# A change to a kernel

A Trainium2 kernel in raw Bass. Each change is traced through the code before it is run; then its result is given, and at the end why.

## The inputs

From the reference program:

~~~python
kernel_name = 'mk_vit_tower_d1_tok_img768_r4_67b490'
~~~

The reference program's inputs, by name, type and shape:

~~~text
x: float32 [64, 3, 128, 128]
L0_tok_conv_w: float32 [192, 3, 16, 16]
L0_tok_conv_b: float32 [192]
L0_tok_wq: float32 [192, 192]
L0_tok_bq: float32 [192]
L0_tok_wk: float32 [192, 192]
L0_tok_bk: float32 [192]
L0_tok_wv: float32 [192, 192]
L0_tok_bv: float32 [192]
L0_tok_wo: float32 [192, 192]
L0_tok_bo: float32 [192]
L0_attn_ln_gamma: float32 [192]
L0_attn_ln_beta: float32 [192]
L0_attn_uv_W: float32 [192, 896]
L0_attn_uv_b: float32 [896]
L0_attn_gamma_qk: float32 [2, 128]
L0_attn_beta_qk: float32 [2, 128]
L0_attn_w_rel: float32 [255]
L0_attn_o_W: float32 [384, 192]
L0_attn_o_b: float32 [192]
L0_ffn_Wr: float32 [8, 192]
L0_ffn_W1: float32 [8, 768, 192]
L0_ffn_b1: float32 [8, 768]
L0_ffn_W2: float32 [8, 192, 768]
L0_ffn_b2: float32 [8, 192]
L0_ffn_sW1: float32 [768, 192]
L0_ffn_sb1: float32 [768]
L0_ffn_sW2: float32 [192, 768]
L0_ffn_sb2: float32 [192]
~~~

## The kernel

This version passes the check below. Parts that the changes do not touch are left out, as marked.

~~~python
import math
from contextlib import ExitStack
import concourse.bass as bass
from concourse import mybir
F32 = mybir.dt.float32
F32R = mybir.dt.float32r
I32 = mybir.dt.int32
U32 = mybir.dt.uint32
ALU = mybir.AluOpType
ACT = mybir.ActivationFunctionType
AX = mybir.AxisListType
P = 128
B, CH, IMG, PATCH = 64, 3, 128, 16
EMB, HEADS = 192, 12
# ... lines 15 to 19 left out
G = T // GT
SUB = GT // P
# ... lines 22 to 30 left out
HID = 4 * EMB
HK = HID // P
SLOT = 2 * P
SLOTS = (T * TOPK) // SLOT + NE - 1
# ... lines 35 to 39 left out
HT, HS = GT // 2, SUB // 2
# ... lines 41 to 44 left out
HALVES = 2 * G
HP = HK // 2
MIXED = 6
def declare(nc):
    shapes = dict(
# ... lines 50 to 52 left out
        b_gau=[1, EMB], w_route=[P, 2, NE], w1=[NE, P, 3, HID], w2=[P, NE, HK, EMB], b2=[1, NE * EMB],
        ws1=[P, 3, HID], ws2=[P, HK, EMB], bs2=[1, EMB], consts=[P, 2 * P + 2 * NE + SLOTS + 2],
# ... lines 55 to 58 left out
    d["out"] = nc.dram_tensor("out", [T + SLOT, EMB], F32, kind="ExternalOutput").ap()
    d["x3t"] = nc.dram_tensor("x3t", [G, P, 2, GT], F32, kind="Internal").ap()
    d["h2"] = nc.dram_tensor("h2_of_groups", [G, P, SUB, EMB], F32, kind="Internal").ap()
    d["slot_rows"] = nc.dram_tensor("slot_rows", [NE * REGION + SLOT, ROW], F32, kind="Internal").ap()
    return d
def least(eng, sem, n):
    if not isinstance(n, int) or n > 0:
# ... lines 66 to 68 left out
class Floor:
    def __init__(self, nc, at):
        self.nc, self.at = nc, at
    def __call__(self, name, shape, dt=F32):
        t = self.nc.alloc_sbuf_tensor_at(name, shape, dt, offset=self.at)
        self.at += -(-4 * math.prod(shape[1:]) // 32) * 32
        return t
# ... lines 76 to 103 left out
        psum = whole.enter_context(nc.psum_tensor("psum", [P, 8, 512], F32))
        tower(nc, d, whole, psum)
def tower(nc, d, scope, psum):
    def sem(name):
        return scope.enter_context(nc.semaphore(name))
    kept = Floor(nc, -(-nc.sbuf_base // 32) * 32)
    w2_flat = kept("w2_sb", [P, NT * ROW + KP * GT])
    w2 = w2_flat[:, 0:NE * HK * EMB].rearrange("p (e c n) -> p e c n", c=HK, n=EMB)
# ... lines 112 to 135 left out
    ones_at = kept.at
    rope = kept("rope_sb", [P, 2, L])
    conv_at = kept.at
# ... lines 139 to 142 left out
    qkv_at = kept.at
    w_qkv = Packed(kept, "w_qkv", 3 * EMB)
    tok = Packed(kept, "tok", GT)
    qk_at = kept.at
# ... lines 147 to 150 left out
    softmax_at = kept.at
# ... lines 152 to 156 left out
    att_end = kept.at
# ... lines 158 to 161 left out
    uv_end = kept.at
# ... lines 163 to 172 left out
    base = kept("base", [P, 2, GT])
    rope_1 = kept("rope_1", [P, 2, GT])
    rope_2 = kept("rope_2", [P, 2, GT])
    qk_t = kept("qk_t", [P, 2, GT])
    v_nat = kept("v_nat", [P, SUB, E_GAU])
    biased = kept("biased", [P, SUB, P])
    gated = kept("gated", [P, EC, GT])
    h2 = kept("h2", [P, SUB, EMB])
    x3 = kept("x3", [P, SUB, EMB])
    x3_t = gated[:, 0:2]
    end_at = kept.at
    ones = Floor(nc, ones_at)("ones", [P, P])
    after_conv = Floor(nc, conv_at)
    ws1 = Packed(after_conv, "ws1", HID)
    xs_t = Packed(after_conv, "xs_t", HT)
    y_slot_at = after_conv.at
    x3_in = after_conv("x3_in", [P, 2, HT])
    out_rows = after_conv("out_rows", [P, 2, HS, EMB])
    y_slot = Floor(nc, y_slot_at)("y_slot", [P, 2, 2, EMB])
    assert after_conv.at <= qkv_at
    after_qkv = Floor(nc, qkv_at)
# ... lines 194 to 200 stand in the diff
    gate = after_qkv("gate", [P, 3, NT])
    meta = after_qkv("meta", [P, SLOTS + 1, 2, 2])
    past = after_qkv("past", [1, SLOTS + 1, NE])
    slot_expert_f = after_qkv("slot_expert_f", [1, SLOTS + 1])
    slot_expert = after_qkv("slot_expert", [1, SLOTS + 1], I32)
    slot_row_f = after_qkv("slot_row_f", [1, SLOTS + 1])
    slot_row = after_qkv("slot_row", [1, SLOTS + 1], I32)
    padded_i = after_qkv("padded_i", [1, NE], I32)
    padded = after_qkv("padded", [1, NE])
    ends = after_qkv("ends", [1, 2, NE])
    jump = after_qkv("jump", [1, NE])
    tokens = after_qkv("tokens", [P, 2], U32)
    assert after_qkv.at <= qk_at
    after_scores = Floor(nc, qk_at)
    ws2_hi = after_scores("ws2_hi", [P, HK, EMB], F32R)
    ws2_lo = after_scores("ws2_lo", [P, HK, EMB], F32R)
    b2_at = after_scores.at
    b2 = after_scores("b2_sb", [P, NE, EMB])
    ws2_raw = Floor(nc, b2_at)("ws2_raw", [P, HK, EMB])
    x_slot_at = after_scores.at
    chosen = after_scores("chosen", [P, TOPK, BT, NE])
# ... lines 222 to 224 left out
    x_slot = Floor(nc, x_slot_at)("x_slot", [P, 2, 2, ROW])
# ... lines 226 to 229 left out
    assert after_scores.at <= softmax_at
    after_softmax = Floor(nc, softmax_at)
    w1_raw = [[after_softmax(f"w1_raw{i}", [P, HID])[:] for i in range(3)], ws1_raw]
    w1_at = after_softmax.at
    w1 = after_softmax("w1", [P, NE * 4 * HID], F32R)
    assert w1_at + 16 * HID <= att_end and w1_at + 3 * 16 * HID <= uv_end and after_softmax.at <= end_at
# ... lines 236 to 239 left out
    def hs_bank(n):
        return (2, 3)[n % 2] if n < HP * MIXED else (2, 3, 6, 7)[n % 4]
    def ys_bank(m):
        return (0, 1)[m % 2] if m < HS * MIXED else (0, 1, 5)[m % 3]
# ... lines 244 to 247 left out
    def h_pair(b):
        return psum[:, (2, 3, 6)[b], :]
# ... lines 250 to 258 left out
    att_turned, proj_done = sem("att_turned"), sem("proj_done")
# ... lines 260 to 274 left out
    biased_ready, kern_ready, gated_ready = sem("biased_ready"), sem("kern_ready"), sem("gated_ready")
    h2_ready, var2_ready, coef2_ready, x3_ready, x3_t_ready = sem("h2_ready"), sem("var2_ready"), sem("coef2_ready"), sem("x3_ready"), sem("x3_t_ready")
    logits_read, coef2_step = sem("logits_read"), sem("coef2_step")
    dve_passed, pe_passed = sem("dve_passed"), sem("pe_passed")
    h2_kept, x3_kept, x3_t_kept = sem("h2_kept"), sem("x3_kept"), sem("x3_t_kept")
    x3t_in, b2_in, w2_in, h2_loaded = sem("x3t_in"), sem("b2_in"), sem("w2_in"), [sem("h2_loaded0"), sem("h2_loaded1")]
    shared_hi, shared_lo, one_rows_copied, bias_scaled = sem("shared_hi"), sem("shared_lo"), sem("one_rows_copied"), sem("bias_scaled")
    x_hi, x_lo, hs_done, hs_hi_ready, hs_lo_ready = sem("x_hi"), sem("x_lo"), sem("hs_done"), sem("hs_hi_ready"), sem("hs_lo_ready")
    ys_done, h2_plus, shared_ready, out_stored = sem("ys_done"), sem("h2_plus"), sem("shared_ready"), sem("out_stored")
    ones_ready, mask_ready, ranks_done, route_step = sem("ones_ready"), sem("mask_ready"), sem("ranks_done"), sem("route_step")
    ranks_read = sem("ranks_read")
    gates_ready = sem("gates_ready")
    gap_ready, gap_exp, table_ready = sem("gap_ready"), sem("gap_exp"), sem("table_ready")
    rows_ready, gate_set, base_set = sem("rows_ready"), sem("gate_set"), sem("base_set")
    sent = [[sem(f"sent{q}_{k}") for k in range(TOPK)] for q in range(len(PARTS))]
    meta_ready = sem("meta_ready")
    x_slot_in = [sem("x_slot_in0"), sem("x_slot_in1")]
    x_turned, x_t_hi, x_t_lo = sem("x_turned"), sem("x_t_hi"), sem("x_t_lo")
    w1_in, w1_hi, w1_lo = [sem("w1_in0"), sem("w1_in1")], sem("w1_hi"), sem("w1_lo")
    w1_by_act, w1_by_dve = sem("w1_by_act"), sem("w1_by_dve")
    h_done, h_by_act, h_by_dve = sem("h_done"), sem("h_by_act"), sem("h_by_dve")
    y_done, y_plain_ready, y_ready = sem("y_done"), sem("y_plain_ready"), sem("y_ready")
# ... lines 297 to 304 stand in the diff
    w_conv_raw = probs[:].rearrange("p s a h k -> p (s a h k)")[:, 0:KP * EMB].rearrange("p (c n) -> p c n", n=EMB)
    patch_weights = [(w_conv_raw, d["w_conv"]), (b_conv, d["b_conv"])]
    qkv_weights = [(t, d["w_qkv"][:, i]) for i, t in enumerate(qkv_raw)]
    weights = [(t, d["w_uv"][:, i]) for i, t in enumerate(uv_raw)]
    weights += [
        (head_mask, d["head_mask"]),
        (w_o, d["w_o"]), (gamma, d["ln_gamma"]), (beta, d["ln_beta"]),
        (qk_gain, d["qk_gain"]), (qk_shift, d["qk_shift"]), (rope, d["rope"]), (rel_bias, d["rel_bias"]),
        (w_gau, d["w_gau"]), (w_route, d["w_route"]), (consts, d["consts"]),
    ]
    N_WEIGHTS = len(weights) + 1
    ALL_WEIGHTS = 16 * N_WEIGHTS
    N_FOLDS = 13
    N_CONST = 11
    def steady(eng, first, both):
        first(0)
        with eng.Fori(1, G - 1) as g:
            both(g)
    def cut(j):
        return slice(P, EMB) if j else slice(0, P)
    def images(t):
# ... lines 326 to 351 left out
    def _(sp):
        for tile, src in patch_weights:
            sp.dma_start(tile[:], src).then_inc(patch_weights_in, 16)
        for i, loaded in enumerate(first_patches_in):
# ... lines 356 to 380 left out
        sp.dma_start(d["slot_rows"][NE * REGION:, :].rearrange("(a p) w -> a (p w)", a=16),
                     d["pad_rows"][0:SLOT, :].rearrange("(a p) w -> a (p w)", a=16)).then_inc(pads_in, 16)
# ... lines 383 to 393 left out
        def load_x3(h):
            g, half = h // 2, h % 2
            sp.wait_ge(x3_t_kept, 32 * g + 32)
            t = slice(HT * half, HT * half + HT)
# ... lines 398 to 404 left out
        def store(h):
            sp.wait_ge(shared_ready, HS * h + HS)
            sp.dma_start(d["out"][HT * h:HT * h + HT, :].rearrange("(s p) e -> p s e", p=P), out_rows[:, h % 2]).then_inc(out_stored, 16)
        def load_w1(e):
            if EARLIER_RAW[e] >= 0:
                sp.wait_ge(w1_hi, 3 * EARLIER_RAW[e] + 3)
                sp.wait_ge(w1_lo, 2 * EARLIER_RAW[e] + 2)
            raw = w1_raw[RAW_OF[e]]
            for i, n in ((0, P), (1, P), (2, REST)):
                sp.dma_start(raw[i][0:n], d["w1"][e, 0:n, i, :]).then_inc(w1_in[RAW_OF[e]], 16)
        def load(s, par):
            row = sp.value_load(slot_row[0:1, bass.ds(s, 1)], min_val=0, max_val=NE * REGION)
            sp.dma_start(x_slot[:, par], d["slot_rows"][bass.ds(row, SLOT), :].rearrange("(j p) w -> p j w", p=P)).then_inc(x_slot_in[par], 16)
        sp.wait_ge(patches_split, KP * G)
        for i, t in enumerate(ws1_raw):
            sp.dma_start(t, d["ws1"][:, i]).then_inc(ws1_in, 16)
        store_h2(G - 3)
        sp.wait_ge(chunk_done, KP * G)
        load_x3(0)
        load_h2(0)
        sp.wait_ge(v_done, 2 * G)
        sp.dma_start(bs2[:], d["bs2"].broadcast_to([P, EMB])).then_inc(bs2_in, 16)
        store_x3(G - 3)
        sp.wait_ge(scores_done, SUB * G)
        sp.dma_start(ws2_raw[:], d["ws2"]).then_inc(ws2_in, 16)
        sp.wait_ge(shared_lo, 3)
        sp.dma_start(b2[:].rearrange("p e n -> p (e n)"), d["b2"].broadcast_to([P, NE * EMB])).then_inc(b2_in, 16)
        sp.wait_ge(proj_done, SUB * G)
        load_w1(0)
        load_w1(1)
        for h in range(HALVES):
            if h + 1 < HALVES:
                sp.wait_ge(x_hi, 3 * h + 3)
                sp.wait_ge(x_lo, 2 * h + 2)
                load_x3(h + 1)
            if h > 0:
                load_h2(h)
                store(h - 1)
            if h in W1_LOADS:
                load_w1(2 + W1_LOADS.index(h))
        for (a, b), part in zip(PARTS, sent):
            for k in range(TOPK):
                sp.wait_ge(part[k], 16 * (b - a))
        sp.wait_ge(table_ready, 1)
        load(0, 0)
        load(1, 1)
        store(HALVES - 1)
        with sp.Fori(0, (SLOTS - 1) // 2) as i:
            sp.wait_ge(x_turned, 2 * i + 1)
            sp.wait_ge(meta_ready, 2 * i + 1)
            load(2 * i + 2, 0)
            sp.wait_ge(x_turned, 2 * i + 2)
            sp.wait_ge(meta_ready, 2 * i + 2)
            load(2 * i + 3, 1)
        sp.wait_ge(out_stored, 16 * HALVES)
    @block.gpsimd
    def _(pool):
        cleared = [q_b[:], k_a[:], k_b[:], v_ones[:]]
        units = [att_t[HC:HC + 1, :, 0, :]]
        units += [v_ones[64 * i:64 * i + 64, :, :, i, HD::VH] for i in range(2)]
        for n, tile in enumerate(cleared + units):
            pool.memset(tile, 0.0 if n < len(cleared) else 1.0).then_inc(const_ready, 1)
            pool.wait_ge(const_ready, n + 1)
        for n, (tile, value) in enumerate(((minus_half, -0.5), (eps, EPS), (one, 1.0), (minus_one, -1.0))):
            pool.memset(tile[:], value).then_inc(const_ready, 1)
            pool.wait_ge(const_ready, len(cleared + units) + n + 1)
        for n, (of, value) in enumerate(((slice(TAIL, REST), 0.0), (slice(TAIL, TAIL + 1), 1.0), (slice(REST - 1, REST), 1.0))):
            pool.memset(biased[of], value).then_inc(rows_set, 1)
            pool.wait_ge(rows_set, n + 1)
        def coef1(g):
            pool.wait_ge(var1_ready, g + 1)
            if not isinstance(g, int) or g > 0:
# ... lines 477 to 538 left out
        for n, (tile, value) in enumerate(((ones[:], 1.0), (x3_in[TAIL:REST, 1, :], 0.0), (x3_in[TAIL:TAIL + 1, 1, :], 1.0),
# ... lines 540 to 575 left out
        pool.wait_ge(out_stored, 16 * HALVES)
        def take_meta(s, par, half):
            pool.wait_ge(x_slot_in[par], 16 * (half + 1))
            apart(pool, pool_passed)
            pool.tensor_copy(meta[:, bass.ds(s, 1)].rearrange("p a j w -> p (a j) w"), x_slot[:, par, :, EMB:ROW]).then_inc(meta_ready, 1)
        def add_rows(s, par, half):
            take_meta(s + 1, 1 - par, half + par)
# ... lines 583 to 597 left out
    def _(act):
        def round_patches(g, chunks=(0, KP)):
            least(act, patches_in, 16 * g)
            for c in range(*chunks):
                if isinstance(g, int) and g == 0:
# ... lines 603 to 639 left out
        def att_t_out(g, s):
            act.wait_ge(att_turned, SUB * g + s + 1)
            least(act, proj_done, SUB * g + s - 1)
# ... lines 643 to 645 left out
        def h1_out(g, s):
            act.wait_ge(proj_done, SUB * g + s + 1)
# ... lines 648 to 779 left out
        def x_hi_out(h):
            act.wait_ge(x3t_in, 32 * (h + 1))
            least(act, hs_done, HP * h)
            act.activation(xs_t.hi[:], x3_in[:, 0, :], ACT.Copy).then_inc(x_hi, 1)
            for part in (xs_t.both[0:TAIL], xs_t.rest[0:TAIL]):
                act.activation(part, x3_in[0:TAIL, 1, :], ACT.Copy).then_inc(x_hi, 1)
        def hs_hi_out(h, pairs=range(HP)):
            least(act, ys_done, HS * h)
            act.wait_ge(v_done, 2 * G)
            for b in pairs:
                n = HP * h + b
                act.wait_ge(hs_done, n + 1)
                act.activation(flat(hs_hi)[:, SLOT * 2 * b:SLOT * 2 * (b + 1)], psum[:, hs_bank(n), :], ACT.Relu).then_inc(hs_hi_ready, 1)
# ... lines 793 to 808 left out
        def last(g):
# ... lines 810 to 826 left out
            x_hi_out(0)
# ... lines 828 to 830 left out
            hs_hi_out(0, (0,))
            h1_out(g, 2)
            hs_hi_out(0, (1,))
            att_t_out(g, 3)
            h1_out(g, 3)
            hs_hi_out(0, (2,))
            x_hi_out(1)
# ... lines 838 to 840 left out
            hs_hi_out(1)
            x_hi_out(2)
# ... lines 843 to 850 left out
            hs_hi_out(2, (0,))
            store_x3_t(b)
            tanh_of(g, 3)
            hs_hi_out(2, (1,))
            tanh_of(g, 4)
            hs_hi_out(2, (2,))
            x_hi_out(3)
            residual(g)
            tanh_of(g, 5)
            tanh_of(g, 6)
            hs_hi_out(3, (0,))
            tanh_of(g, 7)
            hs_hi_out(3, (1,))
            tanh_of(g, 8)
            hs_hi_out(3, (2,))
            x_hi_out(4)
            w1_hi_out(0)
            hs_hi_out(4)
            x_hi_out(5)
            store_h2(g)
            x3_out(g)
            store_x3(g)
            hs_hi_out(5, (0,))
            x3_t_out(g, 0)
            hs_hi_out(5, (1,))
            x3_t_out(g, 1)
            store_x3_t(g)
# ... lines 878 to 887 stand in the diff
                    w1_hi_out(2 + W1_SPLITS.index(h))
        act.wait_ge(patch_weights_in, 32)
        act.activation(w_conv_hi[:], w_conv_raw, ACT.Copy).then_inc(w_conv_rounded, 1)
        round_patches(0)
        act.wait_ge(const_ready, N_CONST)
        act.wait_ge(qkv_in, 48)
        round_weights(act, w_qkv, qkv_raw, qkv_hi)
        act.wait_ge(rows_set, 3)
        for t in (tok, xn_t):
            act.activation(t.rest[TAIL:REST], biased[TAIL:REST].rearrange("p s n -> p (s n)"), ACT.Copy).then_inc(rows_copied, 1)
        conv_out(0, 0)
        conv_out(0, 1)
        act.wait_ge(weights_in, ALL_WEIGHTS)
        q_a_out(0)
        k_out(0)
        v_out(0, 0)
        v_out(0, 1)
        exp(0, 0)
        exp(0, 1)
        probs_t_out(0, 0)
        probs_t_out(0, 1)
        steady(act, front, both)
        last(G - 1)
        def x_t_out(s):
            act.wait_ge(x_turned, s + 1)
            least(act, h_done, HK // 2 * s)
            act.activation(xs_t.hi[:], psum[:, RANKS, 0:SLOT], ACT.Copy).then_inc(x_t_hi, 1)
            for part in (xs_t.both[0:TAIL], xs_t.rest[0:TAIL]):
                act.activation(part, psum[0:TAIL, RANKS, SLOT:2 * SLOT], ACT.Copy).then_inc(x_t_hi, 1)
# ... lines 917 to 923 stand in the diff
            for j in range(2):
                act.wait_ge(y_plain_ready, 2 * s + j + 1)
                act.activation(y_slot[:, j, 1, :], y_slot[:, j, 0, :], ACT.Copy, scale=meta[:, bass.ds(s, 1), j, 0]).then_inc(y_ready, 1)
        def w1_out(s):
            e = act.value_load(slot_expert[0:1, bass.ds(s, 1)], min_val=0, max_val=NE - 1)
            least(act, h_done, HK // 2 * s)
            for now, i in ((ws1.hi, 0), (ws1.both, 2)):
                act.activation(now[:], w1[:, bass.ds(4 * HID * e + HID * i, HID)], ACT.Copy).then_inc(w1_by_act, 1)
        def step(s, par, half):
            h_out(s, par, 0)
            w1_out(s + 1)
            x_t_out(s + 1)
            h_out(s, par, 2)
            y_out(s - 1)
        act.wait_ge(hs_done, HP * HALVES)
# ... lines 939 to 944 stand in the diff
        x_t_out(1)
        h_out(0, 0, 2)
        act.wait_ge(out_stored, 16 * HALVES)
        slots(act, step)
        y_out(SLOTS - 1)
    @block.tensor
    def _(pe):
        def mm(out, lhs, rhs, start, stop):
            return pe.matmul(out, lhs, rhs, start=start, stop=stop)
        def conv(g, chunks=(0, KP)):
            if chunks[0] == 0:
                least(pe, probs_t_act, SUB * g)
                least(pe, probs_t_dve, SUB * g)
            for c in range(*chunks):
                pe.wait_ge(patches_split, KP * g + c + 1)
                for j in range(2):
                    w_hi, w_lo = w_conv_hi[:, c, cut(j)], w_conv_lo[:, c, cut(j)]
                    x_hi, x_lo = patch_hi[:, c % RING, :], patch_lo[:, c % RING, :]
                    for i, (w, x) in enumerate(((w_hi, x_hi), (w_lo, x_hi), (w_hi, x_lo))):
                        m = mm(psum[0:(TAIL if j else P), j, :], w, x, c == 0 and i == 0, c == KP - 1 and i == 2)
                    if j == 0 and c == KP - 1:
# ... lines 966 to 970 left out
        def qk(g, m):
# ... lines 972 to 978 left out
            product(pe, psum[:, 2 + m, :], w_qkv.weights(slice(P * m, P * m + P)), tok.activations(slice(0, GT))).then_inc(qk_done, 1)
        def v(g, half):
            for s in range(2):
                t = P * (2 * half + s)
                m = product(pe, psum[:, half, EMB * s:EMB * s + EMB], tok.activations(slice(t, t + P)),
                            w_qkv.weights(slice(2 * EMB, 3 * EMB)))
            m.then_inc(v_done, 1)
        def scores(g, s):
# ... lines 987 to 993 left out
            for i in range(2):
                t = slice(P * s + L * i, P * s + L * i + L)
# ... lines 996 to 1022 left out
        def proj(g, s):
            pe.wait_ge(att_t_ready, SUB * g + s + 1)
            two(psum[:, 5, 2 * P:2 * P + EMB], lambda k, j: att_t[0:k, s % 2, j, :], lambda k, j: w_o[0:k, j, :]).then_inc(proj_done, 1)
# ... lines 1026 to 1036 left out
        def uv(g, k):
# ... lines 1038 to 1045 left out
            if k < 5:
                col = 2 * E_GAU + P * k if k < 2 else P * (k - 2)
                m = product(pe, psum[:, 6 + k % 2, :], w_uv.weights(slice(col, col + P)), xn_t.activations(slice(0, GT)))
            else:
                t = P * (k - 5)
                m = product(pe, psum[:, 6 + k % 2, 0:E_GAU], xn_t.activations(slice(t, t + P)), w_uv.weights(slice(E_GAU, 2 * E_GAU)))
            m.then_inc(uv_done, 1)
        def gqk(g):
            pe.wait_ge(rope_ready, g + 1)
            pe.wait_ge(silu_ready, 9 * g + 6)
            for s in range(SUB):
                t = slice(P * s, P * s + P)
                m = mm(psum[:, 7, t], qk_t[:, 1, t], qk_t[:, 0, t], True, True)
            m.then_inc(gqk_done, 1)
        def kv(g, c):
# ... lines 1061 to 1064 left out
            for s in range(SUB):
                t = slice(P * s, P * s + P)
# ... lines 1067 to 1077 left out
        def turn_x3(g, j, h1_count):
# ... lines 1079 to 1085 left out
            for s in range(SUB):
                t = slice(P * s, P * s + P)
# ... lines 1088 to 1187 left out
        def hs(h, pairs=range(HP)):
# ... lines 1189 to 1194 left out
            if h == MIXED:
# ... lines 1196 to 1198 left out
            for b in pairs:
                n = HP * h + b
                least(pe, hs_lo_ready, before(hs_bank, n))
                for i in range(2):
                    c = 2 * b + i
                    m = product(pe, psum[:, hs_bank(n), HT * i:HT * i + HT], ws1.weights(slice(P * c, P * c + P)), xs_t.activations(slice(0, HT)))
                m.then_inc(hs_done, 1)
        def ys(h, subtiles=range(HS)):
            if h == 0 and 0 in subtiles:
                pe.wait_ge(shared_hi, 4)
                pe.wait_ge(shared_lo, 3)
                pe.wait_ge(probs_t_act, SUB * G)
                pe.wait_ge(probs_t_dve, SUB * G)
            for s in subtiles:
                m = HS * h + s
                least(pe, shared_ready, before(ys_bank, m))
                if first_use(ys_bank, m) and ys_bank(m) == 5:
                    pe.wait_ge(logits_read, G)
                for c in range(HK):
                    if c % 2 == 0:
                        pe.wait_ge(hs_lo_ready, HP * h + c // 2 + 1)
                    for i, (h_part, w_part) in enumerate(((hs_hi, ws2_hi), (hs_hi, ws2_lo), (hs_lo, ws2_hi))):
                        mul = pe.matmul(psum[:, ys_bank(m), 0:EMB], h_part[:, c, P * s:P * s + P], w_part[:, c, :],
                                        start=(c == 0 and i == 0), stop=(c == HK - 1 and i == 2))
                mul.then_inc(ys_done, 1)
# ... lines 1224 to 1232 left out
        def last(g):
# ... lines 1234 to 1260 left out
            ys(0, (0,))
            turn_xn(g, 0)
            turn_xn(g, 1)
            ys(0, (1,))
# ... lines 1265 to 1267 left out
            ys(1, (0,))
            uv(g, 1)
            ys(1, (1,))
# ... lines 1271 to 1281 left out
            ys(2, (0,))
            gqk(g)
            ys(2, (1,))
# ... lines 1285 to 1287 left out
            hs(3, (1,))
            uv(g, 8)
            hs(3, (2,))
            kv(g, 0)
            ys(3, (0,))
            kv(g, 1)
            ys(3, (1,))
            kv(g, 2)
            hs(4)
            gau(g, 0, (0, 0))
            gau(g, 1, (0, 0))
            ys(4)
            hs(5, (0,))
            turn_x3(g, 0, SUB * g + SUB)
            hs(5, (1,))
            turn_x3(g, 1, 0)
            hs(5, (2,))
            ys(5, (0,))
            route(g, (0, 1))
            route(g, (2, 3))
            ys(5, (1,))
            for h in range(MIXED, HALVES):
# ... lines 1310 to 1316 stand in the diff
        pe.wait_ge(qkv_hi, 3)
        pe.wait_ge(qkv_lo, 3)
        pe.wait_ge(rows_copied, 2)
        for m in range(3):
            qk(0, m)
        v(0, 0)
        v(0, 1)
        scores(0, 0)
        scores(0, 1)
        pe.wait_ge(weights_in, ALL_WEIGHTS)
        pe.wait_ge(const_ready, N_CONST)
        for n in range(2):
            for j in range(2):
                k = TAIL if j else P
                m = mm(psum[0:REST, 6 + n, :], beta[0:k, j, :], uv_raw[j][0:k, 512 * n:512 * n + 512], j == 0, j == 1)
        m.then_inc(fold_done, 1)
        turn_probs(0, 0)
        turn_probs(0, 1)
        pv(0, 0)
        scores(0, 2)
        pv(0, 1)
        steady(pe, front, both)
        last(G - 1)
        def expert(s):
            return pe.value_load(slot_expert[0:1, bass.ds(s, 1)], min_val=0, max_val=NE - 1)
        def turn_x(s, par, half):
            pe.wait_ge(x_slot_in[par], 16 * (half + 1))
            least(pe, x_t_lo, 2 * s)
            for j in range(2):
                pe.transpose(psum[:, RANKS, P * j:P * j + P], x_slot[:, par, j, 0:P], ident)
                m = pe.transpose(psum[0:TAIL, RANKS, SLOT + P * j:SLOT + P * j + P], x_slot[:, par, j, P:EMB], ident)
            m.then_inc(x_turned, 1)
        def h(s):
            pe.wait_ge(w1_by_act, 2 * s + 2)
            pe.wait_ge(w1_by_dve, 2 * s + 2)
# ... lines 1352 to 1357 stand in the diff
                    m = product(pe, h_pair(b)[:, SLOT * i:SLOT * i + SLOT], ws1.weights(slice(P * c, P * c + P)), xs_t.activations(slice(0, SLOT)))
                m.then_inc(h_done, 1)
        def y(s, par, e):
            pe.wait_ge(h_by_act, 2 * s + 2)
            pe.wait_ge(h_by_dve, s + 1)
# ... lines 1363 to 1369 stand in the diff
            before = expert(s - 1)
            h(s)
            turn_x(s + 1, 1 - par, half + par)
# ... lines 1373 to 1381 stand in the diff
        slots(pe, step)
        y(SLOTS - 1, 0, expert(SLOTS - 1))
    @block.vector
    def _(dve):
        def fold(ins, n):
            ins.then_inc(fold_ready, 1)
            dve.wait_ge(fold_ready, n)
        def rotary_tables():
            dve.wait_ge(rows_copied, 2)
            for q in range(2):
                fold(dve.tensor_scalar(rope_tab[:, 0, q, :], rope[:, 0, :], qk_gain[:, q, 0:1], 0.5, ALU.mult, ALU.mult), 5 * q + 1)
                fold(dve.tensor_scalar(rope_tab[:, 1, q, :], rope[:, 1, :], qk_gain[:, q, 1:2], 0.5, ALU.mult, ALU.mult), 5 * q + 2)
                fold(dve.tensor_scalar(rope_tab[:, 2, q, :], rope[:, 0, :], qk_shift[:, q, 0:1], None, ALU.mult), 5 * q + 3)
                fold(dve.tensor_scalar(biased[:, q, 0:L], rope[:, 1, :], qk_shift[:, q, 1:2], None, ALU.mult), 5 * q + 4)
                fold(dve.tensor_tensor(rope_tab[:, 2, q, :], rope_tab[:, 2, q, :], biased[:, q, 0:L], ALU.add), 5 * q + 5)
        def fold_norm():
            dve.wait_ge(fold_done, 1)
            fold(dve.tensor_scalar(uv_raw[0], uv_raw[0], gamma[:, 0:1], None, ALU.mult), 11)
            fold(dve.tensor_scalar(uv_raw[1], uv_raw[1], gamma[:, 1:2], None, ALU.mult), 12)
            raw = uv_raw[2][0:REST].rearrange("p (a b) -> p a b", a=2)
            fold(dve.scalar_tensor_tensor(raw, raw, gamma[0:REST, 2:3], psum[0:REST, 6:8, :], ALU.mult, ALU.add), N_FOLDS)
# ... lines 1403 to 1438 left out
        def normalise(g, s):
# ... lines 1440 to 1442 left out
            for h in range(2):
                r = slice(64 * h, 64 * h + 64)
                dve.reciprocal(inv_sum[r, s % 2, :, :], o[r, :, :, VH * h + HD]).then_inc(inv_ready, 1)
            dve.wait_ge(inv_ready, 2 * (SUB * g + s + 1))
            for h in range(2):
                r = slice(64 * h, 64 * h + 64)
# ... lines 1449 to 1451 left out
        def moments1(g, s):
            dve.wait_ge(h1_ready, SUB * g + s + 1)
            if s == 0 and (not isinstance(g, int) or g > 0):
# ... lines 1455 to 1502 left out
        def h2_out(g, half):
# ... lines 1504 to 1506 left out
            s = slice(2 * half, 2 * half + 2)
# ... lines 1508 to 1609 left out
        def pick(batch, k):
            a, b = BATCHES[batch]
            n = b - a
            logits, at = logits_all[:, a:b], at_expert[:, 0:n]
# ... lines 1614 to 1619 left out
            link(dve.tensor_reduce(at, place[:, 0:n], AX.X, ALU.min))
            link(dve.tensor_tensor(chosen[:, k, 0:n], by_token(experts_iota, n), by_expert(at, n), ALU.is_equal))
# ... lines 1622 to 1638 left out
        def prefix(batch):
            n = BATCHES[batch][1] - BATCHES[batch][0]
            at, hop = 0, 1
            while hop < n:
                link(dve.tensor_tensor(running[:, 1 - at, hop:n], running[:, at, hop:n], running[:, at, 0:n - hop], ALU.add))
                link(dve.tensor_copy(running[:, 1 - at, 0:hop], running[:, at, 0:hop]))
                at, hop = 1 - at, 2 * hop
            return at
        def place_rows(batch, at):
            a, b = BATCHES[batch]
            n = b - a
            link(dve.tensor_tensor(place[:, 0:n], place[:, 0:n], running[:, at, 0:n], ALU.add))
            link(dve.tensor_tensor(place[:, 0:n], place[:, 0:n], by_token(counts[:, batch, :], n), ALU.add))
            link(dve.tensor_tensor(counts[:, batch + 1, :], counts[:, batch, :], running[:, at, n - 1, :], ALU.add))
            for k in range(TOPK):
                link(dve.tensor_tensor(running[:, 1 - at, 0:n], chosen[:, k, 0:n], place[:, 0:n], ALU.mult))
                link(dve.tensor_reduce(rows_f[:, k, a:b], running[:, 1 - at, 0:n], AX.X, ALU.add))
# ... lines 1656 to 1678 left out
        def x_lo_out(h):
            dve.wait_ge(x_hi, 3 * h + 3)
            least(dve, hs_done, HP * h)
            dve.tensor_tensor(xs_t.lo[:], x3_in[:, 0, :], xs_t.hi[:].bitcast(F32), ALU.subtract).then_inc(x_lo, 1)
            dve.tensor_tensor(xs_t.both[TAIL:P], x3_in[0:TAIL, 1, :], xs_t.both[0:TAIL].bitcast(F32), ALU.subtract).then_inc(x_lo, 1)
        def hs_lo_out(h, pairs=range(HP)):
            least(dve, ys_done, HS * h)
            for b in pairs:
                n, cols = HP * h + b, slice(SLOT * 2 * b, SLOT * 2 * (b + 1))
                dve.wait_ge(hs_hi_ready, n + 1)
                dve.scalar_tensor_tensor(flat(hs_lo)[:, cols], psum[:, hs_bank(n), :], 0.0, flat(hs_hi)[:, cols].bitcast(F32), ALU.max, ALU.subtract)\
                   .then_inc(hs_lo_ready, 1)
        def ys_out(h, subtiles=range(HS)):
            if 0 in subtiles:
                dve.wait_ge(h2_loaded[h % 2], 16 * (h // 2 + 1))
                dve.wait_ge(bias_scaled, 1)
                dve.tensor_tensor(out_rows[:, h % 2], out_rows[:, h % 2], bs2[:].unsqueeze(1).broadcast_to([P, HS, EMB]), ALU.add).then_inc(h2_plus, 1)
                dve.wait_ge(h2_plus, h + 1)
            for s in subtiles:
                m = HS * h + s
                dve.wait_ge(ys_done, m + 1)
                row = out_rows[:, h % 2, s, :]
                dve.scalar_tensor_tensor(row, psum[:, ys_bank(m), 0:EMB], 0.1 * TOPK, row, ALU.mult, ALU.add)\
                   .then_inc(shared_ready, 1)
        def w1_lo_out(e):
            dve.wait_ge(w1_hi, 3 * e + 1)
# ... lines 1705 to 1711 stand in the diff
            link(dve.tensor_single_scalar(padded_i[:], padded_i[:], -SLOT, ALU.bitwise_and))
            link(dve.tensor_copy(padded[:], padded_i[:]))
            link(dve.tensor_copy(ends[:, 0], padded[:]))
            last = 0
            for hop in (1, 2, 4):
                link(dve.tensor_tensor(ends[:, 1 - last, hop:], ends[:, last, hop:], ends[:, last, :NE - hop], ALU.add))
# ... lines 1718 to 1723 stand in the diff
            link(dve.tensor_scalar(slot_expert[:], slot_expert_f[:], float(NE - 1), None, ALU.min))
            link(dve.tensor_tensor(past[:], past[:], jump[:].unsqueeze(1).broadcast_to([1, SLOTS + 1, NE]), ALU.mult))
            link(dve.tensor_reduce(slot_row_f[:], past[:], AX.X, ALU.add))
            link(dve.tensor_tensor(slot_row_f[:], slot_row_f[:], slot_starts[head], ALU.add))
            dve.tensor_scalar(slot_row[:], slot_row_f[:], float(NE * REGION), None, ALU.min).then_inc(table_ready, 1)
        def last(g):
            b = g - 1
            normalise(g, 1)
            rope_out(b)
            silu(b, 5)
            shift(g, 3)
            kern_out(b)
            silu(b, 6)
            shared_weights(0)
            probs_t_out(g, 2)
            silu(b, 7)
            normalise(g, 2)
            shared_weights(1)
            probs_t_out(g, 3)
            x_lo_out(0)
            silu(b, 8)
            pick(0, 0)
            shared_weights(2)
            hs_lo_out(0, (0,))
            gate_out(b, 0)
            normalise(g, 3)
            hs_lo_out(0, (1,))
# ... lines 1751 to 1756 left out
            hs_lo_out(0, (2,))
            xn_out(g)
            x_lo_out(1)
# ... lines 1760 to 1764 left out
            ys_out(0)
            h2_out(b, 1)
            moments2(b, 16 * g)
            hs_lo_out(1)
            x_lo_out(2)
            silu(g, 0)
            at = prefix(0)
            silu(g, 1)
            place_rows(0, at)
            gates(0)
            ys_out(1)
            silu(g, 2)
            hs_lo_out(2, (0,))
            silu(g, 3)
            hs_lo_out(2, (1,))
# ... lines 1780 to 1782 left out
            hs_lo_out(2, (2,))
            x_lo_out(3)
            rope_out(g)
            silu(g, 5)
            ys_out(2, (0,))
            kern_out(g)
            ys_out(2, (1,))
            silu(g, 6)
            hs_lo_out(3, (0,))
            silu(g, 7)
            hs_lo_out(3, (1,))
            silu(g, 8)
            hs_lo_out(3, (2,))
            x_lo_out(4)
            gate_out(g, 0)
            ys_out(3, (0,))
            gate_out(g, 1)
            ys_out(3, (1,))
            gate_out(g, 2)
            hs_lo_out(4)
            x_lo_out(5)
            h2_out(g, 0)
            h2_out(g, 1)
            moments2(g, 16 * g + 8)
            w1_lo_out(0)
            ys_out(4)
            hs_lo_out(5)
            x_lo_out(6)
            logits_out(g)
            ys_out(5)
            w1_lo_out(1)
            pick(1, 0)
            pick(1, 1)
            hs_lo_out(6)
            x_lo_out(7)
            read_ranks(1)
            at = prefix(1)
            place_rows(1, at)
# ... lines 1821 to 1833 stand in the diff
        dve.tensor_tensor(w_conv_lo[:], w_conv_raw, w_conv_hi[:].bitcast(F32), ALU.subtract).then_inc(w_conv_split, 1)
        split_patches(0)
        dve.wait_ge(const_ready, N_CONST)
        rest_of_weights(dve, w_qkv, qkv_raw, qkv_hi, qkv_lo)
        tok_lo_out(0, 0)
        tok_lo_out(0, 1)
        dve.wait_ge(weights_in, ALL_WEIGHTS)
        rotary_tables()
        qk_out(0)
        shift(0, 0)
        shift(0, 1)
        probs_t_out(0, 0)
        probs_t_out(0, 1)
        normalise(0, 0)
        shift(0, 2)
        steady(dve, front, both)
        last(G - 1)
        def x_lo_of_slot(s):
            dve.wait_ge(x_t_hi, 3 * s + 3)
            least(dve, h_done, HK // 2 * s)
            dve.tensor_tensor(xs_t.lo[:], psum[:, RANKS, 0:SLOT], xs_t.hi[:].bitcast(F32), ALU.subtract).then_inc(x_t_lo, 1)
            dve.tensor_tensor(xs_t.both[TAIL:P], psum[0:TAIL, RANKS, SLOT:2 * SLOT], xs_t.both[0:TAIL].bitcast(F32), ALU.subtract).then_inc(x_t_lo, 1)
# ... lines 1856 to 1862 stand in the diff
                dve.wait_ge(y_done, 2 * s + j + 1)
                least(dve, y_ready, 2 * s + j - 1)
                dve.tensor_tensor(y_slot[:, j, 0, :], psum[:, j, 0:EMB],
                                  b2[:, bass.ds(e, 1), :].rearrange("p a n -> p (a n)"), ALU.add).then_inc(y_plain_ready, 1)
        def w1_out(s):
            e = dve.value_load(slot_expert[0:1, bass.ds(s, 1)], min_val=0, max_val=NE - 1)
            least(dve, h_done, HK // 2 * s)
            for now, i, n in ((ws1.lo, 1, P), (ws1.rest, 3, REST)):
                dve.tensor_copy(now[:], w1[0:n, bass.ds(4 * HID * e + HID * i, HID)]).then_inc(w1_by_dve, 1)
        def step(s, par, half):
            h_out(s, par)
            w1_out(s + 1)
            x_lo_of_slot(s + 1)
            y_out(s - 1)
        dve.wait_ge(table_ready, 1)
        dve.wait_ge(b2_in, 16)
# ... lines 1879 to 1888 stand in the diff
def lay_out(x):
    import numpy as np
    a = {k: np.asarray(v) for k, v in x.items()}
    def halves(w, bias=None):
        n = w.shape[1]
        t = np.zeros((HC + 1, 2, n), w.dtype)
        t[:HC] = w.reshape(2, HC, n).transpose(1, 0, 2)
        if bias is not None:
            t[HC, 0] = bias
        return t
    def packed(w, bias):
        t = np.zeros((P, 3, w.shape[1]), w.dtype)
        t[:, 0] = w[:P]
        t[:TAIL, 1] = t[TAIL:, 1] = t[:TAIL, 2] = w[P:]
        t[TAIL, 2] = t[REST - 1, 2] = bias
        return t
    def columns(v):
        return np.stack([v[:P], np.concatenate([v[P:], v[P:]])], 1)
    side = IMG // PATCH
    patches = a["x"].reshape(G, B // G, CH, side, PATCH, side, PATCH).transpose(0, 2, 4, 6, 1, 3, 5)
    patches = patches.reshape(G, KP, P, GT).transpose(0, 2, 1, 3)
# ... lines 1910 to 1941 left out
    consts = np.concatenate([
        np.eye(P), np.triu(np.ones((P, P)), 1), np.tile(np.arange(NE), (P, 1)), np.tile(REGION * np.arange(NE), (P, 1)),
        np.tile(SLOT * np.arange(SLOTS + 1), (P, 1)), np.where(np.arange(P) == TAIL, 0.0, -1.0)[:, None],
    ], 1)
    pad_rows = np.zeros((PIECE, ROW), np.float32)
    pad_rows[:, EMB + 1] = T + np.arange(PIECE) % SLOT
    token_ids = (np.arange(NT)[None, :] * P + np.arange(P)[:, None]).astype(np.float32)
    w1 = np.stack([packed(a["L0_ffn_W1"][e].T, a["L0_ffn_b1"][e]) for e in range(NE)])
    w2 = a["L0_ffn_W2"].transpose(0, 2, 1).reshape(NE, HK, P, EMB).transpose(2, 0, 1, 3)
    w = dict(
# ... lines 1952 to 1956 left out
        ws1=packed(a["L0_ffn_sW1"].T, a["L0_ffn_sb1"]), ws2=a["L0_ffn_sW2"].T.reshape(HK, P, EMB).transpose(1, 0, 2),
# ... lines 1958 to 1967 left out
~~~

## The check

Each version is built for the chip and then run in the instruction-level simulator with its race detector on. The run must end, and the outputs must be finite and agree with the reference within bounds. A version can fail by a data race, a semaphore race, a deadlock, NaN or inf, wrong values, a read of memory that it has not written, or a refusal by the build. The simulator fills memory that was never written with NaN and refuses most reads of bytes that still belong to an earlier tile.

## Change 1, to the kernel above

~~~diff
--- before.py
+++ after.py
@@ -194,7 +194,7 @@
     h_t_at = after_qkv.at
     hs_hi = after_qkv("hs_hi", [P, HK, HT], F32R)
     hs_lo = after_qkv("hs_lo", [P, HK, HT], F32R)
-    h_t = Floor(nc, h_t_at)("h_t", [P, 2, HK, SLOT])
+    h_t = [Floor(nc, at)(f"h_t{i}", [P, HK, SLOT]) for i, at in enumerate((softmax_at, h_t_at))]
     bs2 = after_qkv("bs2_sb", [P, EMB])
     rows_f = after_qkv("rows_f", [P, TOPK, NT])
     rows = after_qkv("rows", [P, TOPK, NT], U32)
@@ -297,8 +297,8 @@
     tokens_ready, added, pool_passed = sem("tokens_ready"), sem("added"), sem("pool_passed")
     RAW_OF = (0, 1, 0, 1, 0, 1, 0, 0)
     EARLIER_RAW = tuple(max((i for i in range(e) if RAW_OF[i] == RAW_OF[e]), default=-1) for e in range(NE))
-    W1_LOADS = (5, 6, 7, 8, 9, 11)
-    W1_SPLITS = (6, 7, 8, 9, 10, 12)
+    W1_LOADS = (5, 6, 7, 8, 9, 12)
+    W1_SPLITS = (6, 7, 8, 9, 10, 13)
     qkv_raw = [v_nat[:].rearrange("p s e -> p (s e)")[:, 3 * EMB * i:3 * EMB * i + 3 * EMB] for i in range(2)]
     qkv_raw.append(u_t[:].rearrange("p c t -> p (c t)")[:, 0:3 * EMB])
     uv_raw = [t[:].rearrange("p q t -> p (q t)") for t in (base, rope_1, rope_2)]
@@ -878,10 +878,9 @@
             hs_hi_out(5, (2,))
             x_hi_out(6)
             w1_hi_out(1)
-            for h in range(MIXED, HALVES):
+            for h in range(MIXED, HALVES - 1):
                 hs_hi_out(h)
-                if h + 1 < HALVES:
-                    x_hi_out(h + 1)
+                x_hi_out(h + 1)
                 if h == MIXED:
                     gate_exp(1)
                 if h in W1_SPLITS:
@@ -917,7 +916,7 @@
         def h_out(s, par, b):
             least(act, y_done, 2 * s - 2)
             act.wait_ge(h_done, HK // 2 * s + b + 1)
-            act.activation(h_t[:, par, 2 * b:2 * b + 2, :].rearrange("p c t -> p (c t)"), h_pair(b), ACT.Relu).then_inc(h_by_act, 1)
+            act.activation(h_t[par][:, 2 * b:2 * b + 2, :].rearrange("p c t -> p (c t)"), h_pair(b), ACT.Relu).then_inc(h_by_act, 1)
         def y_out(s):
             act.wait_ge(meta_ready, s + 1)
             least(act, added, 32 * s)
@@ -939,6 +938,7 @@
         act.wait_ge(table_ready, 1)
         w1_out(0)
         x_t_out(0)
+        hs_hi_out(HALVES - 1)
         act.wait_ge(w1_lo, 2 * NE)
         h_out(0, 0, 0)
         w1_out(1)
@@ -1310,7 +1310,7 @@
                 hs(h)
                 if h == MIXED:
                     rank(1)
-                if h + 1 < HALVES:
+                if h < HALVES - 2:
                     ys(h)
         pe.wait_ge(w_conv_split, 1)
         conv(0)
@@ -1352,6 +1352,8 @@
             pe.wait_ge(x_t_hi, 3 * s + 3)
             pe.wait_ge(x_t_lo, 2 * s + 2)
             for b in range(HK // 2):
+                if isinstance(s, int) and s == 0:
+                    pe.wait_ge(hs_lo_ready, HP * HALVES - HP + b)
                 least(pe, *((h_by_dve, s) if b == 1 else (h_by_act, 2 * s - 1 + b // 2)))
                 for i in range(2):
                     c = 2 * b + i
@@ -1363,7 +1365,7 @@
             for j in range(2):
                 least(pe, y_plain_ready, 2 * s + j - 1)
                 for c in range(HK):
-                    m = pe.matmul(psum[:, j, 0:EMB], h_t[:, par, c, P * j:P * j + P],
+                    m = pe.matmul(psum[:, j, 0:EMB], h_t[par][:, c, P * j:P * j + P],
                                   w2[:, bass.ds(e, 1), c, :].rearrange("p a n -> p (a n)"), start=(c == 0), stop=(c == HK - 1))
                 m.then_inc(y_done, 1)
         def step(s, par, half):
@@ -1373,9 +1375,10 @@
             y(s - 1, 1 - par, before)
         pe.wait_ge(ranks_read, len(BATCHES))
         turn_x(0, 0, 0)
-        ys(HALVES - 1)
+        ys(HALVES - 2)
         h(0)
         turn_x(1, 1, 0)
+        ys(HALVES - 1)
         pe.wait_ge(w2_in, 16 * NE)
         pe.wait_ge(table_ready, 1)
         pe.wait_ge(shared_ready, HS * HALVES)
@@ -1705,7 +1708,7 @@
             dve.tensor_tensor(of_expert(e, 1), w1_raw[RAW_OF[e]][0], of_expert(e, 0).bitcast(F32), ALU.subtract).then_inc(w1_lo, 1)
             dve.wait_ge(w1_hi, 3 * e + 2)
             rest_lo(of_expert(e, 3, REST), w1_raw[RAW_OF[e]][2][0:REST]).then_inc(w1_lo, 1)
-        def slot_experts():
+        def expert_ends():
             head = slice(0, 1)
             link(dve.tensor_tensor(padded[:], counts[head, 2, :], region_starts[head], ALU.subtract))
             link(dve.tensor_scalar(padded_i[:], padded[:], float(SLOT - 1), None, ALU.add))
@@ -1718,6 +1721,8 @@
                 link(dve.tensor_copy(ends[:, 1 - last, :hop], ends[:, last, :hop]))
                 last = 1 - last
             link(dve.tensor_scalar(jump[:], padded[:], -1.0, float(REGION), ALU.mult, ALU.add))
+        def slot_experts():
+            head, last = slice(0, 1), 1
             link(dve.tensor_tensor(past[:], slot_starts[head].unsqueeze(2).broadcast_to([1, SLOTS + 1, NE]),
                                    ends[:, last].unsqueeze(1).broadcast_to([1, SLOTS + 1, NE]), ALU.is_ge))
             link(dve.tensor_reduce(slot_expert_f[:], past[:], AX.X, ALU.add))
@@ -1821,13 +1826,16 @@
             gates(1)
             ys_out(6)
             w1_lo_out(2)
-            for h in range(MIXED + 1, HALVES):
+            for h in range(MIXED + 1, HALVES - 1):
                 hs_lo_out(h)
-                if h + 1 < HALVES:
-                    x_lo_out(h + 1)
-                if h == W1_SPLITS[-1]:
+                x_lo_out(h + 1)
+                if h == HALVES - 2:
+                    break
+                ys_out(h)
+                if h == HALVES - 5:
+                    expert_ends()
+                if h == HALVES - 4:
                     slot_experts()
-                ys_out(h)
                 if h in W1_SPLITS:
                     w1_lo_out(2 + W1_SPLITS.index(h))
         dve.wait_ge(w_conv_rounded, 1)
@@ -1856,7 +1864,7 @@
         def h_out(s, par):
             least(dve, y_done, 2 * s - 2)
             dve.wait_ge(h_done, HK // 2 * s + 2)
-            dve.tensor_scalar(h_t[:, par, 2:4, :].rearrange("p c t -> p (c t)"), h_pair(1), 0.0, None, ALU.max).then_inc(h_by_dve, 1)
+            dve.tensor_scalar(h_t[par][:, 2:4, :].rearrange("p c t -> p (c t)"), h_pair(1), 0.0, None, ALU.max).then_inc(h_by_dve, 1)
         def y_out(s):
             e = dve.value_load(slot_expert[0:1, bass.ds(s, 1)], min_val=0, max_val=NE - 1)
             for j in range(2):
@@ -1879,10 +1887,13 @@
         dve.wait_ge(hs_done, HP * HALVES)
         w1_out(0)
         x_lo_of_slot(0)
+        ys_out(HALVES - 2)
+        hs_lo_out(HALVES - 1)
         dve.wait_ge(w1_hi, 3 * NE)
         h_out(0, 0)
         w1_out(1)
         x_lo_of_slot(1)
+        ys_out(HALVES - 1)
         dve.wait_ge(out_stored, 16 * HALVES)
         slots(dve, step)
         y_out(SLOTS - 1)
~~~

### Trace

1. The diff, in order.
- `h_t`: one tile `[P, 2, HK, SLOT]` becomes two of `[P, HK, SLOT]`, at `softmax_at` and `h_t_at`.
- `W1_LOADS`, `W1_SPLITS`: the last entries go 11→12 and 12→13.
- ScalarE `last`: the loop ends one half earlier.
- ScalarE `h_out`: uses `h_t[par]`. After `x_t_out(0)`, `hs_hi_out(HALVES - 1)` is added.
- TensorE loop: `ys(h)` only for `h < HALVES - 2`.
- TensorE `h(0)`: added waits on `hs_lo_ready`. `y`: `h_t[par]`.
- TensorE tail: `turn_x(0)`, `ys(HALVES - 2)`, `h(0)`, `turn_x(1)`, `ys(HALVES - 1)`.
- VectorE: `slot_experts` is split into `expert_ends` and `slot_experts`, both called earlier.
- VectorE loop: it breaks at `HALVES - 2` before `ys_out`.
- VectorE tail: `ys_out(HALVES - 2)` and `hs_lo_out(HALVES - 1)` follow `x_lo_of_slot(0)`; `ys_out(HALVES - 1)` follows `x_lo_of_slot(1)`.
- The SyncE and GpSimd blocks have no hunk.

2. Sizes. HID = 768, HK = 6, HP = 3, SLOT = 256. T is on a left-out line. With 64 images of 8 × 8 patches T = 4096; GT = 512 fits the bank-wide `psum[:, 2 + m, :]`, giving G = 8, SUB = 4, HS = 2, HT = 256, HALVES = 16. The waits below can also be written symbolically.

3. `h_t` bytes. Each part is 6 · 256 · 4 = 6144 bytes per partition. `h_t[0]` at `softmax_at` lies over `w1_raw[0][0]` and `[1]`, 3072 bytes each. Could a raw weight still be unread when it is overwritten? ScalarE has `act.wait_ge(w1_lo, 2 * NE)` before `h_out(0, 0, 0)`, and its own reads are covered by the `h_done` wait in `h_out`, since TensorE's `h(0)` waits for `w1_by_act`. VectorE has `dve.wait_ge(w1_hi, 3 * NE)` before its `h_out(0, 0)`, with its own reads of the raws covered by its `h_done` wait, since `h(0)` waits for `w1_by_dve`. Both sides are covered. `h_t[1]` lies over `hs_hi`, whose last reader is `ys(15)`. TensorE runs `ys(15)` before `h(1)`, and `h_out` of slot 1 waits for `h_done` from `h(1)`; matmuls complete in program order, so this holds too.

4. Expert 7 weights. `RAW_OF[7] = 0` and `EARLIER_RAW[7] = 6`. SyncE issues `load_w1(7)` at h = 12 after `w1_hi` ≥ 21 and `w1_lo` ≥ 14. Expert 6 is split at h = 10 on both engines, expert 7 at h = 13. Order is kept, and h = 13 is inside both shortened loops.

5. The table. `expert_ends` runs at h = 11 and `slot_experts` at h = 12, both after `place_rows(1, at)`. Three hops starting from `last = 0` give 1, 0, 1, so `last = 1` is the right half. `padded`, `ends` and `jump` are written before they are read.

6. The TensorE loop. At h = 13: `hs(13)`, `ys(13)`. At h = 14 and 15 only `hs`. For `hs(15)`, n = 45 to 47 use the four-bank cycle, whose previous users are n = 41 to 43, drained by `hs_lo_out(13)` and `hs_lo_out(14)`. `hs_lo_out(14)` needs `ys_done` ≥ 28, supplied by `ys(0)` to `ys(13)`. `hs(15)` needs its input split, which `x_hi_out(15)` and `x_lo_out(15)` do at h = 14. No stop appears here.

7. The VectorE loop runs h = 7 to 14. At h = 13 it does `ys_out(13)`, bringing `shared_ready` to 2 · 14 = 28. At h = 14 it does `hs_lo_out(14)`, `x_lo_out(15)`, then `break`. So `ys_out(14)` is not done in the loop. After it comes `x_lo_of_slot(0)`, then `ys_out(HALVES - 2)`.

8. Who waits for `ys_out(14)`? SyncE's loop goes through all h. At h = 15 it does `load_h2(15)` and `store(14)`, and `store` begins `sp.wait_ge(shared_ready, HS * h + HS)`, here 2 · 14 + 2 = 30. At h = 14 `store(13)` wants 28, which is met. The value 30 needs both subtiles of `ys_out(14)`.

9. Can `ys_out(14)` be reached? VectorE first stands at `dve.wait_ge(x_t_hi, 3 * s + 3)`, 3 for slot 0. Those increments come from ScalarE's `x_t_out(0)`, which waits `act.wait_ge(x_turned, s + 1)`, 1. That comes from TensorE's `turn_x(0, 0, 0)`, which waits `pe.wait_ge(x_slot_in[par], 16 * (half + 1))`, 16 on `x_slot_in[0]`. The printed incrementer is SyncE's `load`, and `load(0, 0)` is issued only after the `for h in range(HALVES)` loop, the waits on `sent` and `table_ready`. SyncE is held inside that loop at `store(14)`.

10. Is there a second way round? TensorE's own `ys(HALVES - 2)` also stands after `turn_x(0, 0, 0)`, so even the product for half 14 is not issued: `ys_done` stays 28 while `ys_out(14)` wants 29 and 30. Both the producer and the evacuation of half 14 are behind the slot load. The printed body of `ys_out` is where `shared_ready` rises; left-out lines are not counted on for another increment.

11. Comparison with the order before the change. There `ys(14)` and `ys_out(14)` were in the loops, so `store(14)` could pass; only `ys(15)` followed `turn_x(0)`, and its `store(HALVES - 1)` follows `load(0, 0)` and `load(1, 1)`. The change moves half 14 past the turn while the store of half 14 remains before the load. The cycle is thus new.

12. Remaining places. The `h(0)` waits are 45, 46 and 47 on `hs_lo_ready`, for banks 2, 3, 6. `hs_lo_out(15)` precedes VectorE's `h_out(0, 0)`, so these alone would not stop anything. The new `h_t` slices keep contiguous operands of 512 columns, legal for ScalarE and VectorE. None of these is reached before the stop.

13. Weighing. The cycle is SyncE `store(14)` → VectorE `ys_out(14)` → `x_t_hi` → `x_turned` → `x_slot_in[0]` → SyncE `load(0, 0)`. It depends on queue order alone, so it occurs on every schedule, and the moved `h_t` writes come only after it. No earlier race was found in the printed lines. The forecast is a deadlock.

Verdict before the run: it deadlocks (chance of passing: 3 in 100).

### Result

The version deadlocked.

~~~text
DeadlockException: Deadlock detected!
simulate(): machine quiescent with 18 timeline(s) still parked — deadlock:
  Core 0: DVE waits for ACT, ACT waits for PE, PE waits for SP, SP waits for DVE.
  The program has branches, so an instruction said to be still to come may never run.
  Core 0: DVE is stuck at I-7097 (TensorTensor, kernel.py:1862): x_t_hi (Sem224) is 0 and must be >= 3. ACT I-2098 (Activati
~~~

## Trying a fix

Steps 8 to 10 found this: DVE at `x_t_hi` (Sem224), 0 of 3, waits through ACT and PE for SP, held at `store(14)`. The message is cut after DVE's entry. SP must issue both slot loads before `store(14)`; `ys_out(14)` can then keep its moved place.

~~~diff
--- before.py
+++ after.py
@@ -440,5 +440,6 @@
             if h > 0:
                 load_h2(h)
-                store(h - 1)
+                if h + 1 < HALVES:
+                    store(h - 1)
             if h in W1_LOADS:
                 load_w1(2 + W1_LOADS.index(h))
@@ -449,4 +450,5 @@
         load(0, 0)
         load(1, 1)
+        store(HALVES - 2)
         store(HALVES - 1)
         with sp.Fori(0, (SLOTS - 1) // 2) as i:
~~~

SyncE now leaves its loop after `load_h2(15)` and issues both slot loads, so `turn_x(0, 0, 0)` and then `ys_out(14)` can run. `store(14)` still waits for 30 and `store(15)` for 32; the 16 stores and the total of 256 on `out_stored` stay. The left-out wait in `load_h2(15)` likely needs only `store(13)`. The risk left is a race in the moved `h_t` or the tail, hidden until now; the printed waits cover those found. Chance of passing: 87 in 100.

The patched version passed the check.

The pass confirms that moving `store(14)` behind the loads removes the stop; it was not run on a chip. The patch cures the fault and keeps every hunk of the change. "SP must issue both slot loads before `store(14)`" is too strong: `load(0, 0)` is enough, as `ys(14)` precedes `turn_x(1, 1, 0)`, so the store could stand between the loads, untested. The wait inside `load_h2(15)` was guessed from left-out lines.

## Why change 1 failed

A wait cannot be met by work that is queued behind a wait for something that the first waiter issues only later in its own queue. The rule comes from the code: each engine works through its own queue in order. Before the change `ys(14)` and `ys_out(14)` stood in the loops, ahead of the slot turn. A chip would hang too (not run); the Trainium skill's page on debugging hangs lists unsatisfiable semaphore waits as a cause.

The trace in hindsight. The forecast was right. Steps 7 to 9 decided it, and step 11 correctly names what protected the kernel before. Recounted values hold: 45, 46 and 47 on `hs_lo_ready`, 21 and 14 for expert 7, 6144 bytes per `h_t` part. Step 2 rests on the left-out line for T, and step 10 partly on left-out lines for other increments of `shared_ready`. The pass of the patched version agrees with steps 3 to 6 and 12, which found no fault in the moved `h_t`, expert 7, the table or the banks. One phrase of step 1 is false: it says that `expert_ends` and the new `slot_experts` are both called earlier. The old `slot_experts` ran at h = 12, the old `W1_SPLITS[-1]`, before `ys_out(12)`. `expert_ends` now runs at h = 11, which is earlier, but the new `slot_experts` runs at h = 12 after `ys_out(12)`, which is later. This does not touch the forecast.

To carry over. When a stage of a software pipeline is moved past a load for the next phase, check the waits of the queue that issues that load, even if the diff leaves its block untouched: a store there may still wait for the moved stage.
